# A change to a kernel

A Trainium2 kernel in raw Bass. Each change is traced through the code before it is run; then its result is given, and at the end why.

## The inputs

From the reference program:

~~~python
kernel_name = 'mk_xattn_ffn_d1_seqx_r4_57e658'
~~~

The reference program's inputs, by name, type and shape:

~~~text
x: float32 [4, 512, 256]
ctx_1024: float32 [4, 1601, 256]
L0_xattn_Wq: float32 [256, 256]
L0_xattn_bq: float32 [256]
L0_xattn_Wk: float32 [256, 256]
L0_xattn_bk: float32 [256]
L0_xattn_Wv: float32 [256, 256]
L0_xattn_bv: float32 [256]
L0_xattn_Wo: float32 [256, 256]
L0_xattn_bo: float32 [256]
L0_ffn_gate_w: float32 [8, 256]
L0_ffn_w_up: float32 [8, 768, 256]
L0_ffn_w_down: float32 [8, 256, 384]
L0_ffn_sg_gate: float32 [384, 256]
L0_ffn_sg_up: float32 [384, 256]
L0_ffn_sg_down: float32 [256, 384]
~~~

## The kernel

This version passes the check below. Parts that the changes do not touch are left out, as marked.

~~~python
from contextlib import ExitStack
import concourse.bass as bass
from concourse import mybir
P = 128
F32 = mybir.dt.float32
F32R = mybir.dt.float32r
BF16 = mybir.dt.bfloat16
I32 = mybir.dt.int32
ALU = mybir.AluOpType
ACT = mybir.ActivationFunctionType
AX = mybir.AxisListType
NUM_HEADS = 16
# ... lines 13 to 15 left out
DMA = 16
def build(nc, x, ctxT, wqT, bq, wkT, bk, wvT, bv, woT, bo, gwT, wupT, wdnT, sgT, suT, sdT, out):
    B, S, D = x.shape
    H = NUM_HEADS
    DK = D // H
    HG = P // 32
    NG = H // HG
    HH = P // DK
    C = D // P
    QT = S // P
    N = B * S
    T = N // P
    E = gwT.shape[1]
    HALF = sgT.shape[1]
    M = HALF // P
# ... lines 31 to 39 stand in the diff
    ROWS = DK * len(Q_PART)
    assert S == 512 and D == 256 and H == 2 * HH and ROWS == 96
    with ExitStack() as ctx:
        def sb(name, shape, dt=F32):
# ... lines 44 to 52 stand in the diff
        xs_all = sb("x_res", [P, T, D])
        wdn = sb("w_down", [P, M, E * D])
        wsg = sb("w_sg", [P, C, HALF])
        wsu = sb("w_su", [P, C, HALF])
        wsd = sb("w_sd", [P, M, D])
        gw = sb("gate_w", [P, C, E])
        ident = sb("ident", [P, P])
        identb = sb("identb", [P, P], BF16)
# ... lines 61 to 73 stand in the diff
        mean = sb("mean", [P, T])
        rstd = sb("rstd", [P, T])
        std = sb("std", [P, T])
        credit = sb("credit", [P, 2])
        KB = 256
        REGION = 140 * KB
        with nc.sbuf_tensor("attention", [P, REGION], F32) as attention:
            pass
        MOE = 39 * KB
# ... lines 83 to 89 stand in the diff
        with nc.sbuf_tensor("wup", [P, C, E * 2 * HALF], F32) as wup:
            pass
        wup_lo = sb("wup_lo", [P, C, E * 2 * HALF], F32R)
        region, size, used = [attention], [REGION], [0]
        def part(words):
            lo = used[0]
            used[0] += words
            assert used[0] <= size[0], used[0] / KB
            return region[0][:, lo:lo + words]
# ... lines 99 to 119 left out
        wq = part(C * D).rearrange("p (c n) -> p c n", c=C)
        wk = part(C * D).rearrange("p (c n) -> p c n", c=C)
        wv = part(C * D).rearrange("p (c n) -> p c n", c=C)
        wo = part(C * D).rearrange("p (c n) -> p c n", c=C)
        bv_bc = part(D)
        bo_bc = part(D)
# ... lines 126 to 135 stand in the diff
        TE = T * E
        parts_of(moe, C * N)
        e_x = part(2 * D).rearrange("p (a d) -> p a d", a=2)
        e_sg = part(2 * HALF).rearrange("p (a d) -> p a d", a=2)
# ... lines 140 to 148 stand in the diff
        lg, io, io8, oh1, oh2, ra, rb, rslot = (te() for _ in range(8))
        selb = part(TE // 2).bitcast(BF16).rearrange("p (t e) -> p t e", e=E)
        m1, m2, i1, i2, dl, ex, sm = (part(T) for _ in range(7))
        k128 = part(E * T).rearrange("p (e k) -> p e k", e=E)
        upto = part(E * E).rearrange("p (a b) -> p a b", a=E)
        tot, tiles_of, ends, base = (part(E) for _ in range(4))
        ee = part(E * E).rearrange("p (a b) -> p a b", a=E)
# ... lines 156 to 167 stand in the diff
            ("val_ready", "part1_ready", "rem_ready", "part2_ready", "parts_ready"))
        rows_in = [sem("rows_in0"), sem("rows_in1")]
        mpart_step, mparts_ready, max_in = (sem(n) for n in
            ("mpart_step", "mparts_ready", "max_in"))
        bo_added = sem("bo_added")
        pv_full, pv_free = sem("pv_full"), sem("pv_free")
        a_full, a_free, b_full, b_free = sem("a_full"), sem("a_free"), sem("b_full"), sem("b_free")
# ... lines 175 to 192 stand in the diff
            return 1 if k < 2 else min(HG, 512 // (S - k * P))
        R_JOBS = [(k, h, heads_in_pair(k)) for k in range(QT - 1, -1, -1) for h in range(0, HG, heads_in_pair(k))]
        A_GRP = len(R_JOBS)
# ... lines 196 to 207 left out
        assert [n for kind, n in SLOT if kind == "R"] == list(range(A_GRP))
        assert [n for kind, n in SLOT if kind == "S"] == list(range(S_N))
# ... lines 210 to 217 left out
        assert B == 4
        assert A_PER % 2 == 0 and B_PER % 3 == 0 and B_SLOT % 3 == 0
        def bank(par):
            return Bk[:, (par - B) % 3, :]
# ... lines 222 to 228 stand in the diff
        block = ctx.enter_context(nc.Block())
        @block.sync
        def _(sp):
            x_t = x.rearrange("b (k p) d -> b p k d", p=P)
            def load_x(b):
                sp.dma_start(xs_all[:, b * QT:(b + 1) * QT, :], x_t[b]).then_inc(ld_x[b], DMA)
            def load_ctx(b, done):
                sp.dma_start(cT[:, :, b * S:(b + 1) * S],
                             ctxT[b].rearrange("(c p) n -> p c n", p=P)[:, :, 0:S]).then_inc(done, DMA)
# ... lines 238 to 252 left out
            def stack(half, u):
                for a, (dst, order) in enumerate(((qstack, Q_PART), (kstack, K_PART))):
                    sp.wait_ge(parts_ready, 2 * u + a + 1)
                    for j, part_of in enumerate(order):
                        sp.dma_start(dst[DK * j:DK * (j + 1), half, :, :],
                                     parts[:, a, part_of, :]).then_inc(rows_in[half], DMA)
            def max_rows(g, n):
                sp.wait_ge(b_free, n + 1)
                h = g % 2 * HG
# ... lines 262 to 271 stand in the diff
                if not final:
                    sp.wait_ge(a_full, A_PRO + b * A_PER - 1)
                    sp.dma_start(cV, ctxT[bass.ds(b + 1, 1)].rearrange("o (c p) n -> p (o c) n", p=P)[:, :, 0:S]
# ... lines 275 to 281 stand in the diff
                if final:
# ... lines 283 to 339 stand in the diff
            g.memset(ident[:], 0.0).then_inc(pads, 1)
            pool.wait_ge(pads, 1)
            g.affine_select(out=ident[:], in_=ident[:], compare_op=ALU.not_equal, fill=1.0, base=0,
                            pattern=[[-1, P]], channel_multiplier=1).then_inc(consts, 1)
# ... lines 344 to 348 left out
            g.affine_select(out=identb[:], in_=identb[:], compare_op=ALU.not_equal, fill=1.0, base=0,
                            pattern=[[-1, P]], channel_multiplier=1).then_inc(consts, 1)
            g.affine_select(out=maskb[:], in_=maskb[:], compare_op=ALU.is_ge, fill=MASKED, base=0,
                            pattern=[[-1, P]], channel_multiplier=1).then_inc(consts, 1)
            g.affine_select(out=beforeb[:], in_=beforeb[:], compare_op=ALU.is_ge, fill=1.0, base=0,
                            pattern=[[-1, P]], channel_multiplier=1).then_inc(consts, 1)
            pool.wait_ge(consts, 4)
            g.memset(kstack[ROWS:P], 1.0).then_inc(fills, 1)
# ... lines 357 to 365 stand in the diff
            pool.wait_ge(xs_ready, B)
            g.tensor_tensor(xs_all[:], xs_all[:],
                            bo_bc.rearrange("p (o d) -> p o d", o=1).to_broadcast([P, T, D]),
                            ALU.add).then_inc(bo_added, 1)
            def pool_turn(signal, count):
                pool.wait_ge(signal, count)
                pool.sem_inc(pool_turns)
            def remainders(u):
                for a in range(2):
                    pool_turn(part1_ready, 2 * u + a + 1)
                    g.tensor_tensor(rem[:, a, :], val[:, a, :], parts[:, a, 0, :], ALU.subtract).then_inc(rem_ready, 1)
            def part3(u):
                for a in range(2):
                    pool_turn(part2_ready, 2 * u + a + 1)
                    g.tensor_tensor(parts[:, a, 2, :], rem[:, a, :], parts[:, a, 1, :],
                                    ALU.subtract).then_inc(parts_ready, 1)
            def mask_group(n, last=False, split=None):
                if split is not None:
                    remainders(split)
                for k in range(QT):
# ... lines 386 to 390 left out
                    g.affine_select(out=diag, in_=diag, compare_op=ALU.is_ge, fill=0.0, base=0,
                                    pattern=[[0, HG], [1, P]], channel_multiplier=-1).then_inc(p_masked, 1)
# ... lines 393 to 399 left out
            g.iota(io, [[0, T], [1, E]], base=0, channel_multiplier=0,
                   allow_small_or_imprecise_dtypes=True).then_inc(rconsts, 1)
            g.iota(io8, [[0, T], [1, E]], base=E, channel_multiplier=0,
                   allow_small_or_imprecise_dtypes=True).then_inc(rconsts, 1)
            g.iota(k128, [[0, E], [P, T]], base=0, channel_multiplier=0,
                   allow_small_or_imprecise_dtypes=True).then_inc(rconsts, 1)
            g.iota(tio, [[1, NT], [0, E]], base=0, channel_multiplier=0,
                   allow_small_or_imprecise_dtypes=True).then_inc(rconsts, 1)
            g.memset(upto, 1.0).then_inc(rconsts, 1)
# ... lines 409 to 434 stand in the diff
            def ln_transposes(b):
                pe.wait_ge(xs_ready, b + 1)
                for c in range(C):
                    for j in range(QT):
                        last = tr(Bk[:, 2 * LN_PAIR[b] + c, j * P:(j + 1) * P],
                                  xs[b % 2][:, j, c * P:(c + 1) * P], ident[:])
                last.then_inc(b_full, 1)
            def rowmax_scores(g, j, n, par):
# ... lines 443 to 446 left out
                for i in range(heads):
                    h = g % 2 * HG + h0 + i
                    dst = pair(A, par)[:, i // in_bank, i % in_bank * w:(i % in_bank + 1) * w]
# ... lines 450 to 470 left out
            def probs_v(g, count, k):
                if k == 0:
                    pe.wait_ge(pv_free, count)
                pe.wait_ge(p_masked, count * QT + k + 1)
# ... lines 475 to 508 left out
            pe.wait_ge(fills, 3)
# ... lines 510 to 520 left out
            def slot(g, count, n_b, par_b, rows=None, projection=None, wait_rows=None,
# ... lines 522 to 528 left out
                for kind, j in SLOT:
# ... lines 530 to 533 left out
                    elif kind == "S":
                        if j == 0:
                            pe.wait_ge(max_in, DMA * (count + 1))
# ... lines 537 to 543 left out
            def ln2_transposes(b):
                pe.wait_ge(xs_ready, B + b + 1)
# ... lines 546 to 551 left out
            def logits(b):
                if b == 0:
                    pe.wait_ge(ld_moe, DMA * (4 + M))
# ... lines 555 to 567 left out
            def batch(b, final):
                n_a, par_a = A_PRO + b * A_PER, A_PRO
                n_b, par_b = B_ATT + b * B_PER, B_ATT
                count = b * NG
# ... lines 572 to 577 left out
                for g in range(1, NG):
# ... lines 579 to 581 left out
                    rows = None if final and g == 3 else (n_a, par_a)
                    slot(g, count + g, n_b, par_b, rows, projection, wait_rows)
# ... lines 584 to 597 left out
                pe.wait_ge(pv_free, count + NG)
# ... lines 599 to 626 left out
                for k in range(QT):
                    for c in range(C):
                        last = mm(pair(A, par_a)[:, k // 2, (k % 2) * D:(k % 2 + 1) * D],
                                  attnT[:, c, k * P:(k + 1) * P], wo[:, c, :], start=c == 0, stop=c == C - 1)
                last.then_inc(a_full, 1)
                if not final:
                    pe.wait_ge(a_free, n_a)
# ... lines 634 to 643 stand in the diff
                    last.then_inc(s_up, 1)
            def shared_down(b):
                pe.wait_ge(s_yfree, b + 1)
                for m in range(M):
                    pe.wait_ge(s_h, b * M + m + 1)
                    for j in range(QT):
                        last = mm(Bk[:, 2 + j // 2, (j % 2) * D:(j % 2 + 1) * D], sg[:, m, j * P:(j + 1) * P],
                                  wsd[:, m, :], start=m == 0 and j % 2 == 0, stop=m == M - 1,
                                  skip_group_check=True)
                last.then_inc(s_y, 1)
# ... lines 654 to 664 left out
            rank = Bk[:, 2, 0:TE].rearrange("p (t e) -> p t e", e=E)
            mm(rank, beforeb[:], selb, start=True, stop=False, skip_group_check=True)
            for s in range(1, T):
                mm(rank[:, s:T, :], onesb[:], selb[:, 0:T - s, :], start=False, stop=s == T - 1,
                   skip_group_check=True)
            for t in range(T):
# ... lines 671 to 679 stand in the diff
                for c in range(C):
                    last = tr(Bk[:, 0, c * P:(c + 1) * P], e_x[:, a, c * P:(c + 1) * P], ident[:])
                last.then_inc(e_xt, 1)
            def expert(t):
                return pe.value_load(expert_of[0:1, bass.ds(t, 1)], min_val=0, max_val=E - 1)
            def up(t, a, e):
                pe.wait_ge(e_xTr, t + 1)
                for i in range(2):
                    for c in range(C):
                        cols = bass.ds(e * (2 * HALF) + i * HALF, HALF)
                        dst = A[:, 2 * a + i, 0:HALF]
# ... lines 691 to 699 left out
            def down(t, a, e, load=None):
                pe.wait_ge(e_hTr, t + 1)
                pe.wait_ge(e_yr, t + 1)
                for m in range(M):
                    last = mm(Bk[:, 2, 0:D], e_hT[:, a, m, :], wdn[:, m, bass.ds(e * D, D)],
                              start=m == 0, stop=m == M - 1)
                    if m == 1 and load is not None:
                        e_next = expert(load)
# ... lines 708 to 713 stand in the diff
            pe.wait_ge(e_in[1], DMA)
            pe.wait_ge(e_xTr, 1)
            rows_t(1)
# ... lines 717 to 723 stand in the diff
            with pe.Fori(0, (NT - 3) // 2) as i:
                t = 2 * i + 1
                for a in (1, 0):
                    pe.wait_ge(e_hTr, t)
                    hidden_t(t, a)
                    e_down = expert(t - 1)
                    pe.wait_ge(e_in[a], DMA * (i + (2 if a else 3)))
# ... lines 731 to 734 left out
            e_last = [expert(t) for t in range(NT - 3, NT)]
            pe.wait_ge(e_hTr, NT - 2)
            hidden_t(NT - 2, 1)
            down(NT - 3, 0, e_last[0])
            pe.wait_ge(e_hTr, NT - 1)
# ... lines 740 to 750 stand in the diff
            def deviations(i, lo, hi):
                act.wait_ge(ln_step, 5 * (i + 1))
# ... lines 753 to 764 left out
            def ln_copy(b):
                act.wait_ge(b_full, LN_JOB[b] + 1)
                copy(xnT[:, :, b * S:(b + 1) * S], pair(Bk, LN_PAIR[b])).then_inc(b_free, 1)
# ... lines 768 to 790 left out
            def ln2_copies(b):
                for c in range(C):
                    n = B_LN2[b] + c
                    act.wait_ge(b_full, n + 1)
                    copy(xn2T[:, c, b * S:(b + 1) * S], bank(n)).then_inc(b_free, 1)
            def p_v(g, count):
                act.wait_ge(pv_full, count + 1)
                copy(oT[:, g, :], pv_bank).then_inc(pv_free, 1)
            def batch(b, final):
                n, par = B_ATT + b * B_PER, B_ATT
                n_a = A_PRO + b * A_PER
                count = b * NG
# ... lines 803 to 833 left out
            ln2_copies(2)
            logits_copy(0)
# ... lines 836 to 855 stand in the diff
                act.wait_ge(e_xt, t + 1)
                copy(e_xT_hi[:, a], Bk[:, 0, 0:C * P].rearrange("p (c n) -> p c n", c=C)).then_inc(e_xhi, 1)
            def silu(t, a):
                act.wait_ge(e_up, t + 1)
                nc.scalar.activation(e_sg[:, a, :], A[:, 2 * a, 0:HALF], ACT.Silu).then_inc(e_sgr, 1)
            def hidden_t(t, a):
                act.wait_ge(e_ht, t + 1)
                copy(e_hT[:, a], Bk[:, 1, 0:M * P].rearrange("p (c n) -> p c n", c=M)).then_inc(e_hTr, 1)
# ... lines 864 to 870 left out
            with act.Fori(0, (NT - 3) // 2) as i:
# ... lines 872 to 875 left out
                hidden_t(t + 1, 0)
                rows_t(t + 3, 0)
# ... lines 878 to 885 stand in the diff
            def moments(i, lo, hi, seen):
                me, mo, qe, qo = (stats[:, lo:hi, k] for k in (1, 4, 2, 5))
                mean_, a, c = mean[:, lo:hi], st_a[:, lo:hi], st_c[:, lo:hi]
                dve.wait_ge(st_done, seen)
                v.tensor_tensor(mean_, me, mo, ALU.add).then_inc(ln_step, 1)
                v.tensor_tensor(c, qe, qo, ALU.add).then_inc(ln_step, 1)
                v.tensor_tensor(a, me, mo, ALU.subtract).then_inc(ln_step, 1)
                dve.wait_ge(ln_step, 5 * i + 3)
                v.scalar_tensor_tensor(out=a, in0=a, scalar=0.25, in1=a, op0=ALU.mult,
                                       op1=ALU.mult).then_inc(ln_step, 1)
                v.tensor_scalar(mean_, mean_, 0.5, None, ALU.mult).then_inc(mean_done, 1)
                v.tensor_scalar(c, c, 1.0 / D, EPS, ALU.mult, ALU.add).then_inc(mean_done, 1)
                dve.wait_ge(ln_step, 5 * i + 4)
                dve.wait_ge(mean_done, 3 * i + 2)
                v.tensor_tensor(a, a, c, ALU.add).then_inc(ln_step, 1)
# ... lines 901 to 909 left out
            def statistics(b):
                dve.wait_ge(ld_x[b], DMA)
                for j in range(QT):
                    v.bn_stats(stats[:, b * QT + j, :], xs_all[:, b * QT + j, :]).then_inc(st_done, 1)
# ... lines 914 to 919 left out
            def remainders(u):
                for a in range(2):
                    dve.wait_ge(part1_ready, 2 * u + a + 1)
                    v.tensor_tensor(rem[:, a, :], val[:, a, :], parts[:, a, 0, :], ALU.subtract).then_inc(rem_ready, 1)
# ... lines 924 to 930 left out
            normalised(0, lambda j: xs[0][:, j:j + 1, :]).then_inc(xs_ready, 1)
# ... lines 932 to 936 left out
            def add_v(n, par):
# ... lines 938 to 940 left out
                v.tensor_tensor(vaug[:, :, :, 0:DK], vv, bb, ALU.add).then_inc(a_free, 1)
            dve.wait_ge(fills, 3)
# ... lines 943 to 947 left out
            normalised(1, lambda j: xs[1][:, j:j + 1, :]).then_inc(xs_ready, 1)
            def rowmax(j, n, par):
                k, h, heads = R_JOBS[j]
                dve.wait_ge(a_full, n + 1)
                if k:
                    src = pair(A, par)[:, :, 0:heads // 2 * (k + 1) * P].rearrange("p a (h n) -> p a h n",
                                                                                 h=heads // 2)
                    dst = mneg[:, k, h:h + heads].rearrange("p (a h) -> p a h", a=2)
                else:
                    src = pair(A, par)[:, 0, :].rearrange("p (h n) -> p h n", h=HG)
                    dst = mneg[:, k, :]
                v.tensor_reduce(dst, src, AX.X, ALU.max, negate=True).then_inc(a_free, 1)
            def max_parts(n, g_count):
# ... lines 961 to 964 left out
                v.tensor_tensor(mrem, mneg, mparts[:, :, 0, :], ALU.subtract).then_inc(mpart_step, 1)
# ... lines 966 to 968 left out
                v.tensor_tensor(mparts[:, :, 2, :], mrem, mparts[:, :, 1, :], ALU.subtract).then_inc(mparts_ready, 1)
            for g in range(2):
# ... lines 971 to 978 left out
                if g == 0:
                    for b in range(2, B):
                        dve.wait_ge(b_full, LN_JOB[b - 2] + 1)
                        normalised(b, lambda j: xs[b % 2][:, j:j + 1, :]).then_inc(xs_ready, 1)
            def batch(b, final):
# ... lines 984 to 995 left out
                if final:
                    moments(2, 0, T - QT, 2 * T - QT)
                    normalised(0, ln2_row(0)).then_inc(xs_ready, 1)
                    normalised(1, ln2_row(1)).then_inc(xs_ready, 1)
                for i in range(2):
# ... lines 1001 to 1005 left out
                    v.tensor_tensor(attn[:, 2 * i:2 * i + 2, :].rearrange("p k (h i) -> p k h i", h=H),
                                    o[:, :, :, 0:DK],
                                    rci.rearrange("p k (h o) -> p k h o", o=1).to_broadcast([P, 2, H, DK]),
                                    ALU.mult).then_inc(a_free, 1)
# ... lines 1010 to 1013 left out
                if final:
                    normalised(2, ln2_row(2)).then_inc(xs_ready, 1)
                dve.wait_ge(a_full, n + 1)
                rows = xs_all[:, bass.ds(b * QT, QT), :]
                v.tensor_tensor(rows, pair(A, par).rearrange("p a (k d) -> p (a k) d", k=2), rows,
                                ALU.add).then_inc(a_free, 1)
                dve.wait_ge(a_free, n + 1)
                for j in range(QT):
                    v.bn_stats(stats[:, bass.ds(b * QT + j, 1), :],
                               xs_all[:, bass.ds(b * QT + j, 1), :]).then_inc(st_done, 1)
# ... lines 1024 to 1030 left out
            normalised(3, ln2_row(3)).then_inc(xs_ready, 1)
            steps = [0]
            def link(ins):
                steps[0] += 1
                ins.then_inc(route, 1)
                dve.wait_ge(route, steps[0])
# ... lines 1037 to 1048 stand in the diff
                rows = xs_all[:, bass.ds(b * QT, QT), :]
                v.tensor_tensor(rows, Bk[:, 2:4, :].rearrange("p a (k d) -> p (a k) d", k=2), rows,
                                ALU.add).then_inc(s_yfree, 1)
            link(v.tensor_reduce(m1, lg, AX.X, ALU.max))
            link(v.tensor_tensor(ra, lg, over_e(m1), ALU.is_equal))
            link(v.scalar_tensor_tensor(out=ra, in0=ra, scalar=-float(E), in1=io8, op0=ALU.mult, op1=ALU.add))
            link(v.tensor_reduce(i1, ra, AX.X, ALU.min))
            link(v.tensor_tensor(oh1, io, over_e(i1), ALU.is_equal))
            link(v.scalar_tensor_tensor(out=rb, in0=oh1, scalar=LOWEST, in1=lg, op0=ALU.mult, op1=ALU.add))
            link(v.tensor_reduce(m2, rb, AX.X, ALU.max))
            link(v.tensor_tensor(ra, rb, over_e(m2), ALU.is_equal))
            link(v.scalar_tensor_tensor(out=ra, in0=ra, scalar=-float(E), in1=io8, op0=ALU.mult, op1=ALU.add))
# ... lines 1061 to 1070 stand in the diff
            link(v.tensor_tensor(ee, tiles_of.rearrange("p (o e) -> p o e", o=1).to_broadcast([P, E, E]), upto,
# ... lines 1072 to 1094 stand in the diff
                for i in SPLIT_AT[b]:
                    dve.wait_ge(up_hi, i + 1)
                    v.tensor_tensor(piece(wup_lo, i), piece(wup, i), piece(wup_hi, i),
                                    ALU.subtract).then_inc(up_lo, 1)
            def rows_lo(t, a):
                dve.wait_ge(e_xhi, t + 1)
                v.tensor_tensor(e_xT_lo[:, a], Bk[:, 0, 0:C * P].rearrange("p (c n) -> p c n", c=C),
                                e_xT_hi[:, a], ALU.subtract).then_inc(e_xTr, 1)
# ... lines 1103 to 1119 stand in the diff
            hidden(1, 1)
            rows_lo(2, 0)
            hidden(2, 0)
# ... lines 1123 to 1161 stand in the diff
    import numpy as np
    import concourse.bacc as bacc
# ... lines 1164 to 1189 left out
~~~

## The check

Each version is built for the chip and then run in the instruction-level simulator with its race detector on. The run must end, and the outputs must be finite and agree with the reference within bounds. A version can fail by a data race, a semaphore race, a deadlock, NaN or inf, wrong values, a read of memory that it has not written, or a refusal by the build. The simulator fills memory that was never written with NaN and refuses most reads of bytes that still belong to an earlier tile.

## Change 1, to the kernel above

~~~diff
--- before.py
+++ after.py
@@ -31,9 +31,9 @@
     TOP_K = 2
     NT = (TOP_K * N + E * (P - 1)) // P
     NT += 1 - NT % 2
-    N_SHARED_1 = B - 1
-    Z = NT // (4 * (B - 1) + 1)
-    assert NT == Z * (4 * (B - 1) + 1) and M == B - 1
+    assert M == B - 1
+    NJ = TOP_K * T
+    NCOL = 5
     SCALE = float(DK) ** -0.5
     Q_PART = (0, 0, 1, 1, 0, 2)
     K_PART = (0, 1, 0, 1, 2, 0)
@@ -44,9 +44,8 @@
             return ctx.enter_context(nc.sbuf_tensor(name, shape, dt))
         def sem(name):
             return ctx.enter_context(nc.semaphore(name))
-        XW = D + 2
-        xg = nc.dram_tensor("x_by_slot", (NT * P, XW), F32, kind="Internal").ap()
-        yc = nc.dram_tensor("y_by_choice", (3 * N + P, D), F32, kind="Internal").ap()
+        xn_d = nc.dram_tensor("normed_rows", (N + P, D), F32, kind="Internal").ap()
+        acc = nc.dram_tensor("sum_rows", (N + P, D), F32, kind="Internal").ap()
         A = ctx.enter_context(nc.psum_tensor("set_a", [P, 4, 512], F32))
         Bk = ctx.enter_context(nc.psum_tensor("set_b", [P, 4, 512], F32))
         pv_bank = Bk[:, 3, :]
@@ -61,13 +60,9 @@
         maskb = sb("maskb", [P, P], BF16)
         beforeb = sb("beforeb", [P, P], BF16)
         onesb = sb("onesb", [P, P], BF16)
-        slots = sb("slots", [P, TOP_K, T], I32)
-        wts = sb("wts", [P, TOP_K, T])
         expert_of = sb("expert_of", [P, NT], I32)
-        expert_f = sb("expert_f", [P, NT])
-        e_who = sb("e_who", [P, 2, 2])
-        e_second = sb("e_second", [P, 2])
-        e_dst = sb("e_dst", [P, 2], I32)
+        token_of = sb("token_of", [P, NT], I32)
+        weight_of = sb("weight_of", [P, NT])
         stats = sb("stats", [P, T, 6])
         st_a = sb("st_a", [P, T])
         st_c = sb("st_c", [P, T])
@@ -83,7 +78,7 @@
         moe = sb("moe", [P, MOE])
         e_xT_hi = sb("e_xT_hi", [P, 2, C, P], F32R)
         e_xT_lo = sb("e_xT_lo", [P, 2, C, P], F32R)
-        ROUTER = 10 * KB
+        ROUTER = 34 * KB
         with nc.sbuf_tensor("router", [P, ROUTER], F32) as router:
             pass
         wup_hi = sb("wup_hi", [P, C, E * 2 * HALF], F32R)
@@ -126,10 +121,10 @@
         rc = part(QT * H).rearrange("p (k h) -> p k h", k=QT)
         bqc = part(2)
         bkc = part(2)
-        zeros = part(XW)
+        zeros = part(D)
         xs = [attn, attnT.rearrange("p c (k d) -> p (c k) d", d=D)]
         parts_of(moe, MOE)
-        xn2 = part(T * XW).rearrange("p (t d) -> p t d", t=T)
+        xn2 = part(T * D).rearrange("p (t d) -> p t d", t=T)
         xn2T = part(C * N).rearrange("p (c n) -> p c n", c=C)
         sg = part(M * S).rearrange("p (m n) -> p m n", m=M)
         lgT = [sg[0:E, b % M, :] for b in range(B)]
@@ -140,9 +135,6 @@
         e_h = part(2 * HALF).rearrange("p (a d) -> p a d", a=2)
         e_hT = part(2 * M * P).rearrange("p (a c n) -> p a c n", a=2, c=M)
         e_y = part(2 * D).rearrange("p (a d) -> p a d", a=2)
-        NYB = 4
-        yb = [xn2T[:, 0, a * S:(a + 1) * S].rearrange("p (k d) -> p k d", k=TOP_K) for a in range(3)]
-        yb += [xn2T[:, 1, 0:S].rearrange("p (k d) -> p k d", k=TOP_K)]
         parts_of(router, ROUTER)
         def te():
             return part(TE).rearrange("p (t e) -> p t e", e=E)
@@ -156,12 +148,28 @@
         tio = part(NT * E).rearrange("p (t e) -> p t e", e=E)
         tcmp = part(NT * E).rearrange("p (t e) -> p t e", e=E)
         tnum = part(NT)
-        slotf = part(TOP_K * T).rearrange("p (k t) -> p k t", k=TOP_K)
+        expert_f = part(NT)
+        tok = part(NT)
+        slotf = part(NJ).rearrange("p (k t) -> p k t", k=TOP_K)
+        slot_hi = part(NJ).bitcast(I32).rearrange("p (k t) -> p k t", k=TOP_K)
+        slot_lo = part(NJ).rearrange("p (k t) -> p k t", k=TOP_K)
+        own_lo = part(NJ).rearrange("p (k t) -> p k t", k=TOP_K)
+        wts = part(NJ).rearrange("p (k t) -> p k t", k=TOP_K)
+        wrem = part(NJ).rearrange("p (k t) -> p k t", k=TOP_K)
+        wpart = part(3 * NJ // 2).bitcast(BF16).rearrange("p (i k t) -> p i k t", i=3, k=TOP_K)
+        io_slot = part(P // 2).bitcast(BF16)
+        io_tile = part(NT)
+        row_of = part(NJ).rearrange("p (k t) -> p k t", k=TOP_K)
+        io_p = part(1)
+        io_np = part(1)
+        in_tile = part(NJ * NT // 2).bitcast(BF16).rearrange("p (j t) -> p j t", j=NJ)
+        at_slot = part(NJ * P // 2).bitcast(BF16).rearrange("p (j i) -> p j i", j=NJ)
+        at_tile = part(NJ * NCOL * NT // 2).bitcast(BF16).rearrange("p (j c t) -> p j c t", j=NJ, c=NCOL)
         ld_x = [sem(f"ld_x{b}") for b in range(B)]
         ld_k, ld_q, ld_ctx, ld_v, ld_o, ld_cv, ld_moe, ld_up = (sem(n) for n in
             ("ld_k", "ld_q", "ld_ctx", "ld_v", "ld_o", "ld_cv", "ld_moe", "ld_up"))
-        xg_zeroed = sem("xg_zeroed")
         consts, pads, fills, pad_rows = sem("consts"), sem("pads"), sem("fills"), sem("pad_rows")
+        xn_stored, acc_stored = sem("xn_stored"), sem("acc_stored")
         st_done, ln_step, std_ready, xs_ready = sem("st_done"), sem("ln_step"), sem("std_ready"), sem("xs_ready")
         mean_done = sem("mean_done")
         val_ready, part1_ready, rem_ready, part2_ready, parts_ready = (sem(n) for n in
@@ -175,18 +183,16 @@
         p_masked, rc_ready, pool_turns = sem("p_masked"), sem("rc_ready"), sem("pool_turns")
         lt_full, lt_read, lg_read, logits_full, route, d_ready, ex_ready, sel_ready = (sem(n) for n in
             ("lt_full", "lt_read", "lg_read", "logits_full", "route", "d_ready", "ex_ready", "sel_ready"))
-        rank_full, slots_ready = sem("rank_full"), sem("slots_ready")
-        rconsts, scattered, experts_known = sem("rconsts"), sem("scattered"), sem("experts_known")
+        rank_full, rank_read = sem("rank_full"), sem("rank_read")
+        rconsts, experts_known = sem("rconsts"), sem("experts_known")
+        hot_built, hot_full, lists_ready = sem("hot_built"), sem("hot_full"), sem("lists_ready")
         s_up, s_sg, s_h, s_y, s_yfree = (sem(n) for n in ("s_up", "s_sg", "s_h", "s_y", "s_yfree"))
         e_in = [sem("e_in0"), sem("e_in1")]
-        who_in = [sem("who_in0"), sem("who_in1")]
-        second, dst_ready = sem("second"), sem("dst_ready")
-        e_out = [sem("e_out0"), sem("e_out1")]
+        added = sem("added")
         up_hi, up_lo, wts_ready, e_xhi = (sem(n) for n in ("up_hi", "up_lo", "wts_ready", "e_xhi"))
         e_xt, e_xTr, e_up, e_sgr, e_hr, e_ht, e_hTr, e_yf, e_yr = (sem(n) for n in
             ("e_xt", "e_xTr", "e_up", "e_sgr", "e_hr", "e_ht", "e_hTr", "e_yf", "e_yr"))
-        y_in = [sem(f"y_in{i}") for i in range(NYB)]
-        comb1, comb2, stored = sem("comb1"), sem("comb2"), sem("stored")
+        stored = sem("stored")
         def heads_in_pair(k):
             return max(2, min(HG, 1024 // ((k + 1) * P)) & ~1)
         def heads_in_bank(k):
@@ -222,7 +228,7 @@
         def pair(bank_set, n):
             return bank_set[:, n % 2 * 2:n % 2 * 2 + 2, :]
         SPLITS = 8
-        SPLIT_AT = [range(0, 4), range(4, SPLITS)] + [()] * (N_SHARED_1 - 2)
+        SPLIT_AT = [(), (), range(0, 4), range(4, SPLITS)]
         def piece(w, i):
             cut = C * E * 2 * HALF // SPLITS
             return w[:].rearrange("p c n -> p (c n)")[:, i * cut:(i + 1) * cut]
@@ -262,10 +268,6 @@
                 sp.dma_start(qstack[ROWS:ROWS + 3, g // 2, h:h + HG, :], mrows[0:3 * HG, :]).then_inc(max_in, DMA)
             stack(0, 0)
             stack(1, 1)
-            def zero_rows(piece):
-                sp.dma_start(xg[bass.ds(piece * Z * P, Z * P), :].rearrange("(t p) d -> p t d", p=P),
-                             zeros.rearrange("p (o d) -> p o d", o=1).to_broadcast([P, Z, XW])
-                             ).then_inc(xg_zeroed, DMA)
             max_rows(0, MAX_0)
             def batch(b, final):
                 n_b = B_ATT + b * B_PER
@@ -275,7 +277,6 @@
                                  ).then_inc(ld_cv, DMA)
                 max_rows(2, n_b + MAX_AT)
                 if not final:
-                    zero_rows(4 * b + 1)
                     sp.wait_ge(b_full, n_b + B_SLOT)
                     stack(0, 2 * b + 2)
                 max_rows(3, n_b + B_SLOT + MAX_AT)
@@ -283,57 +284,34 @@
                     for w, w_dram in ((wsg, sgT), (wsu, suT), (wsd, sdT), (gw, gwT)):
                         sp.dma_start(w[:], w_dram.rearrange("(c p) n -> p c n", p=P)).then_inc(ld_moe, DMA)
                 else:
-                    zero_rows(4 * b + 2)
-                    zero_rows(4 * b + 3)
                     max_rows(0, n_b + 2 * B_SLOT + MAX_AT)
-                    zero_rows(4 * b + 4)
                     sp.wait_ge(b_full, n_b + 3 * B_SLOT)
                     stack(1, 2 * b + 3)
                     max_rows(1, n_b + 3 * B_SLOT + MAX_AT)
                     sp.dma_start(wdn[:, bass.ds(b, 1), :], wdnT[bass.ds(b * P, P)].rearrange("p (o n) -> p o n", o=1)
                                  ).then_inc(ld_moe, DMA)
-            sp.wait_ge(pad_rows, 1)
-            zero_rows(0)
+            sp.wait_ge(fills, 3)
+            for rows in (xn_d, acc):
+                sp.dma_start(rows[N:N + P, :], zeros).then_inc(pad_rows, DMA)
             max_rows(1, B_GRP0 + MAX_AT)
             with sp.Fori(0, B - 1) as b:
                 batch(b, False)
             batch(B - 1, True)
+            def rows_of(dram, b):
+                return dram[b * S:(b + 1) * S].rearrange("(k p) d -> p k d", p=P)
+            for b in range(B - 1):
+                sp.wait_ge(xs_ready, B + b + 1)
+                sp.dma_start(rows_of(xn_d, b), xn2[:, b * QT:(b + 1) * QT, :]).then_inc(xn_stored, DMA)
             sp.wait_ge(a_free, A_ALL)
             for c in range(C):
                 sp.dma_start(wup[:, c, :], wupT[c * P:(c + 1) * P]).then_inc(ld_up, DMA)
-            xg_t = xg.rearrange("(t p) d -> t p d", p=P)
-            sp.wait_ge(scattered, DMA * TOP_K * T)
-            for a in range(2):
-                sp.dma_start(e_x[:, a, :], xg_t[a][:, 0:D]).then_inc(e_in[a], DMA)
-            for a in range(2):
-                sp.dma_start(e_who[:, a, :], xg_t[a][:, D:XW]).then_inc(who_in[a], DMA)
-            for t in range(2, 5):
-                sp.wait_ge(e_xt, t - 1)
-                sp.dma_start(e_x[:, t % 2, :], xg_t[t][:, 0:D]).then_inc(e_in[t % 2], DMA)
-            with sp.Fori(0, (NT - 5) // 2) as i:
-                for a in (1, 0):
-                    t = 2 * i + (1 if a else 2)
-                    sp.wait_ge(e_xt, t + 3)
-                    sp.dma_start(e_x[:, a, :], xg[bass.ds((t + 4) * P, P), 0:D]).then_inc(e_in[a], DMA)
-                    sp.wait_ge(dst_ready, t)
-                    sp.dma_start(e_who[:, 1 - a, :], xg[bass.ds((t + 1) * P, P), D:XW]).then_inc(who_in[1 - a], DMA)
-            for t in range(NT - 3, NT):
-                sp.wait_ge(dst_ready, t - 1)
-                sp.dma_start(e_who[:, t % 2, :], xg_t[t][:, D:XW]).then_inc(who_in[t % 2], DMA)
-            def results_in(t):
-                sp.dma_start(yb[t % NYB], yc[0:TOP_K * N].rearrange("(k t p) d -> t p k d", k=TOP_K, p=P)[t]
-                             ).then_inc(y_in[t % NYB], DMA)
-            for a in range(2):
-                sp.wait_ge(e_out[a], DMA * ((NT - a + 1) // 2))
-            o_t = out.rearrange("b (k p) d -> (b k) p d", p=P)
-            for t in range(NYB):
-                results_in(t)
-            for t in range(T):
-                sp.wait_ge(comb2, t + 1)
-                sp.dma_start(o_t[t], xs_all[:, t, :]).then_inc(stored, DMA)
-                if t + NYB < T:
-                    results_in(t + NYB)
-            sp.wait_ge(stored, DMA * T)
+            for b in range(B):
+                sp.wait_ge(s_yfree, b + 2)
+                sp.dma_start(rows_of(acc, b), xs_all[:, b * QT:(b + 1) * QT, :]).then_inc(acc_stored, DMA)
+            sp.wait_ge(added, DMA * NT)
+            sp.dma_start(out.rearrange("b (k p) d -> (b k) (p d)", p=P),
+                         acc[0:N].rearrange("(t p) d -> t (p d)", p=P)).then_inc(stored, DMA)
+            sp.wait_ge(stored, DMA)
         @block.gpsimd
         def _(pool):
             g = nc.gpsimd
@@ -357,9 +335,6 @@
             pool.wait_ge(fills, 1)
             g.memset(zeros, 0.0).then_inc(fills, 1)
             g.memset(vaug, 1.0).then_inc(fills, 1)
-            pool.wait_ge(fills, 2)
-            g.iota(zeros[:, D:D + 1], [[0, 1]], base=2 * N, channel_multiplier=1,
-                   allow_small_or_imprecise_dtypes=True).then_inc(pad_rows, 1)
             g.memset(credit[:, 0:1], 0.0).then_inc(s_yfree, 1)
             g.memset(credit[:, 1:2], 0.0).then_inc(e_yr, 1)
             pool.wait_ge(ld_o, DMA * 2)
@@ -409,26 +384,35 @@
             pool.wait_ge(rconsts, 5)
             g.affine_select(out=upto, in_=upto, compare_op=ALU.is_ge, fill=0.0, base=0,
                             pattern=[[1, E], [-1, E]], channel_multiplier=0).then_inc(rconsts, 1)
-            g.iota(xn2[:, :, D:D + 1], [[P, T], [0, 1]], base=0, channel_multiplier=1,
-                   allow_small_or_imprecise_dtypes=True).then_inc(rconsts, 1)
-            pool.wait_ge(rconsts, 7)
-            pool.wait_ge(xg_zeroed, DMA * (NT // Z))
-            pool.wait_ge(slots_ready, TOP_K)
-            for t in range(T):
-                for k in range(TOP_K):
-                    g.indirect_dma_start(xg, bass.IndirectOffsetOnAxis(slots[:, k, t:t + 1], 0),
-                                         xn2[:, t, :], None).then_inc(scattered, DMA)
-            def rows_out(t, a, before):
-                if before is not None:
-                    pool.wait_ge(*before)
-                pool.wait_ge(dst_ready, t + 1)
+            def count(dst, pattern, base, per_partition):
+                g.iota(dst, pattern, base=base, channel_multiplier=per_partition,
+                       allow_small_or_imprecise_dtypes=True).then_inc(rconsts, 1)
+            count(io_slot, [[1, P]], 0, 0)
+            count(io_tile, [[1, NT]], 0, 0)
+            count(row_of, [[0, TOP_K], [P, T]], -N, 0)
+            count(io_p, [[0, 1]], 0, 1)
+            count(io_np, [[0, 1]], N, 1)
+            pool.wait_ge(pad_rows, 2 * DMA)
+            pool.wait_ge(xn_stored, DMA * B)
+            pool.wait_ge(lists_ready, 1)
+            def rows_in_tile(t):
+                g.indirect_dma_start(e_x[:, t % 2, :], None, xn_d,
+                                     bass.IndirectOffsetOnAxis(token_of[:, t:t + 1], 0)).then_inc(e_in[t % 2], DMA)
+            def add_rows(t):
+                pool.wait_ge(added, DMA * t)
                 pool_turn(e_yr, t + 2)
-                g.indirect_dma_start(yc, bass.IndirectOffsetOnAxis(e_dst[:, a:a + 1], 0),
-                                     e_y[:, a, :], None).then_inc(e_out[a], DMA)
-            rows_out(0, 0, None)
-            with pool.Fori(0, (NT - 1) // 2) as i:
-                rows_out(2 * i + 1, 1, (e_out[0], DMA * (i + 1)))
-                rows_out(2 * i + 2, 0, (e_out[1], DMA * (i + 1)))
+                g.indirect_dma_start(acc, bass.IndirectOffsetOnAxis(token_of[:, t:t + 1], 0),
+                                     e_y[:, t % 2, :], None, compute_op=ALU.add).then_inc(added, DMA)
+            for t in range(3):
+                if t > 1:
+                    pool_turn(e_xt, t - 1)
+                rows_in_tile(t)
+            pool.wait_ge(acc_stored, DMA * B)
+            for t in range(NT):
+                if t + 3 < NT:
+                    pool_turn(e_xt, t + 2)
+                    rows_in_tile(t + 3)
+                add_rows(t)
         @block.tensor
         def _(pe):
             mm, tr = nc.tensor.matmul, nc.tensor.transpose
@@ -634,10 +618,13 @@
             with pe.Fori(0, B - 1) as b:
                 batch(b, False)
             batch(B - 1, True)
-            gu = [(A[:, 0, :], A[:, 1, :]), (A[:, 2, :], A[:, 3, :]), (Bk[:, 0, :], Bk[:, 1, :])]
+            gu = [(A[:, 0, :], A[:, 1, :]), (A[:, 2, :], A[:, 3, :])]
             def shared_up(b, lo=0, hi=M):
                 for m in range(lo, hi):
-                    for w, dst in zip((wsg, wsu), gu[m]):
+                    n = b * M + m
+                    if n > 1:
+                        pe.wait_ge(s_h, n - 1)
+                    for w, dst in zip((wsg, wsu), gu[n % 2]):
                         for c in range(C):
                             last = mm(dst, w[:, c, m * P:(m + 1) * P], xn2T[:, c, bass.ds(b * S, S)],
                                       start=c == 0, stop=c == C - 1)
@@ -671,9 +658,16 @@
                 last = mm(Bk[:, 3, 0:E], onesb[:], selb[:, t, :], start=t == 0, stop=t == T - 1)
             last.then_inc(rank_full, 1)
             shared_up(0, 1)
-            pe.wait_ge(slots_ready, TOP_K)
+            pe.wait_ge(rank_read, 2)
             shared_down(0)
-            for b in range(1, N_SHARED_1):
+            shared_up(1)
+            pe.wait_ge(hot_built, 1)
+            for j in range(NJ):
+                last = mm(Bk[:, 0, 0:NCOL * NT], at_slot[:, j, :],
+                          at_tile[:, j, :, :].rearrange("p c t -> p (c t)"), start=j == 0, stop=j == NJ - 1)
+            last.then_inc(hot_full, 1)
+            shared_down(1)
+            for b in range(2, B):
                 shared_up(b)
                 shared_down(b)
             def rows_t(a):
@@ -708,6 +702,7 @@
                 last.then_inc(e_yf, 1)
                 return e_next if load is not None else None
             pe.wait_ge(up_lo, SPLITS)
+            pe.wait_ge(s_h, B * M)
             pe.wait_ge(experts_known, 1)
             pe.wait_ge(e_in[0], DMA)
             rows_t(0)
@@ -717,7 +712,7 @@
             up(0, 0, expert(0))
             up(1, 1, expert(1))
             hidden_t(0, 0)
-            pe.wait_ge(s_yfree, N_SHARED_1 + 1)
+            pe.wait_ge(s_yfree, B + 1)
             pe.wait_ge(e_in[0], 2 * DMA)
             rows_t(0)
             up(2, 0, expert(2))
@@ -740,11 +735,6 @@
             hidden_t(NT - 1, 0)
             down(NT - 2, 1, e_last[1])
             down(NT - 1, 0, e_last[2])
-            pe.wait_ge(e_hTr, NT)
-            pe.wait_ge(e_yr, NT + 1)
-            for b in range(N_SHARED_1, B):
-                shared_up(b)
-                shared_down(b)
         @block.scalar
         def _(act):
             copy = lambda o, i: nc.scalar.activation(o, i, ACT.Copy)
@@ -836,20 +826,23 @@
             logits_copy(1)
             deviations(3, T - QT, T)
             logits_copy(2)
+            act.wait_ge(xs_ready, 2 * B)
+            nc.scalar.dma_start(xn_d[(B - 1) * S:N].rearrange("(k p) d -> p k d", p=P),
+                                xn2[:, (B - 1) * QT:T, :]).then_inc(xn_stored, DMA)
             ln2_copies(3)
             logits_copy(3)
             act.wait_ge(d_ready, 1)
             nc.scalar.activation(ex, dl, ACT.Exp).then_inc(ex_ready, 1)
-            gate = [A[:, 0, :], A[:, 2, :], Bk[:, 0, :]]
+            gate = [A[:, 0, :], A[:, 2, :]]
             def shared_silu(b):
                 for m in range(M):
                     act.wait_ge(s_up, b * M + m + 1)
-                    nc.scalar.activation(sg[:, m, :], gate[m], ACT.Silu).then_inc(s_sg, 1)
-            for b in range(N_SHARED_1):
+                    nc.scalar.activation(sg[:, m, :], gate[(b * M + m) % 2], ACT.Silu).then_inc(s_sg, 1)
+            for b in range(B):
                 shared_silu(b)
-                if b == 0:
+                if b == 1:
                     act.wait_ge(ld_up, DMA * C)
-                    act.wait_ge(wts_ready, 1)
+                    act.wait_ge(lists_ready, 1)
                 for i in SPLIT_AT[b]:
                     copy(piece(wup_hi, i), piece(wup, i)).then_inc(up_hi, 1)
             def rows_t(t, a):
@@ -878,8 +871,6 @@
                 silu(t + 3, 0)
             hidden_t(NT - 2, 1)
             hidden_t(NT - 1, 0)
-            for b in range(N_SHARED_1, B):
-                shared_silu(b)
         @block.vector
         def _(dve):
             v = nc.vector
@@ -1037,12 +1028,12 @@
             def over_e(col):
                 return col.rearrange("p (t o) -> p t o", o=1).to_broadcast([P, T, E])
             dve.wait_ge(logits_full, 1)
-            dve.wait_ge(rconsts, 6)
+            dve.wait_ge(rconsts, 11)
             v.tensor_copy(lg, A[:, 2, 0:TE].rearrange("p (t e) -> p t e", e=E)).then_inc(lg_read, 1)
             dve.wait_ge(lg_read, 1)
             def shared_h(b, m):
                 dve.wait_ge(s_sg, b * M + m + 1)
-                up_ = (A[:, 1, :], A[:, 3, :], Bk[:, 1, :])[m]
+                up_ = (A[:, 1, :], A[:, 3, :])[(b * M + m) % 2]
                 v.tensor_tensor(sg[:, m, :], up_, sg[:, m, :], ALU.mult).then_inc(s_h, 1)
             def shared_y(b):
                 dve.wait_ge(s_y, b + 1)
@@ -1061,10 +1052,11 @@
             link(v.tensor_reduce(i2, ra, AX.X, ALU.min))
             link(v.tensor_tensor(oh2, io, over_e(i2), ALU.is_equal))
             v.tensor_tensor(dl, m2, m1, ALU.subtract).then_inc(d_ready, 1)
-            link(v.tensor_copy(xn2[:, :, D + 1:D + 2], i1.rearrange("p (t o) -> p t o", o=1)))
             v.tensor_tensor(selb, oh1, oh2, ALU.add).then_inc(sel_ready, 1)
+            shared_h(0, 0)
             dve.wait_ge(rank_full, 1)
-            link(v.tensor_copy(tot, Bk[:, 3, 0:E]))
+            v.tensor_copy(tot, Bk[:, 3, 0:E]).then_inc(rank_read, 1)
+            dve.wait_ge(rank_read, 1)
             link(v.tensor_tensor(k128, tot.rearrange("p (e o) -> p e o", o=1).to_broadcast([P, E, T]), k128,
                                  ALU.is_gt))
             link(v.tensor_reduce(tiles_of, k128, AX.X, ALU.add))
@@ -1072,23 +1064,60 @@
                                  ALU.mult))
             link(v.tensor_reduce(ends, ee, AX.X, ALU.add))
             link(v.tensor_tensor(base, ends, tiles_of, ALU.subtract))
-            link(v.scalar_tensor_tensor(
+            v.scalar_tensor_tensor(
                 out=rslot, in0=base.rearrange("p (o e) -> p o e", o=1).to_broadcast([P, T, E]), scalar=float(P),
-                in1=Bk[:, 2, 0:TE].rearrange("p (t e) -> p t e", e=E), op0=ALU.mult, op1=ALU.add))
+                in1=Bk[:, 2, 0:TE].rearrange("p (t e) -> p t e", e=E), op0=ALU.mult, op1=ALU.add
+                ).then_inc(rank_read, 1)
+            dve.wait_ge(rank_read, 2)
             link(v.tensor_tensor(tcmp, ends.rearrange("p (o e) -> p o e", o=1).to_broadcast([P, NT, E]), tio,
                                  ALU.is_le))
             link(v.tensor_reduce(tnum, tcmp, AX.X, ALU.add))
-            link(v.tensor_scalar(expert_f[:], tnum, float(E - 1), None, ALU.min))
-            v.tensor_copy(expert_of[:], expert_f[:]).then_inc(experts_known, 1)
+            link(v.tensor_scalar(expert_f, tnum, float(E - 1), None, ALU.min))
+            v.tensor_copy(expert_of[:], expert_f).then_inc(experts_known, 1)
             for k, oh in enumerate((oh1, oh2)):
                 link(v.tensor_tensor(oh, oh, rslot, ALU.mult))
                 link(v.tensor_reduce(slotf[:, k, :], oh, AX.X, ALU.add))
-                v.tensor_copy(slots[:, k, :], slotf[:, k, :]).then_inc(slots_ready, 1)
+            shared_h(0, 1)
+            link(v.tensor_scalar(slot_hi, slotf, 1.0 / P, -0.5 + 0.5 / P, ALU.mult, ALU.add))
+            link(v.scalar_tensor_tensor(out=slot_lo, in0=slot_hi, scalar=-float(P), in1=slotf,
+                                        op0=ALU.mult, op1=ALU.add))
+            v.tensor_scalar(own_lo, slot_lo, -1.0, io_p, ALU.mult, ALU.add)
+            def per_row(col):
+                return col.rearrange("p k (t o) -> p (k t) o", o=1).to_broadcast([P, NJ, NT])
+            link(v.tensor_tensor(in_tile, per_row(slot_hi),
+                                 io_tile.rearrange("p (o t) -> p o t", o=1).to_broadcast([P, NJ, NT]),
+                                 ALU.is_equal))
+            v.tensor_tensor(at_tile[:, :, 0, :], in_tile, per_row(row_of), ALU.mult)
+            v.tensor_tensor(at_tile[:, :, 1, :], in_tile, per_row(own_lo), ALU.mult)
+            shared_h(0, 2)
             dve.wait_ge(ex_ready, 1)
             link(v.tensor_scalar(sm, ex, 1.0, None, ALU.add))
             link(v.reciprocal(wts[:, 0, :], sm))
-            v.tensor_tensor(wts[:, 1, :], ex, wts[:, 0, :], ALU.mult).then_inc(wts_ready, 1)
-            for b in range(N_SHARED_1):
+            link(v.tensor_tensor(wts[:, 1, :], ex, wts[:, 0, :], ALU.mult))
+            link(v.tensor_copy(wpart[:, 0], wts))
+            link(v.tensor_tensor(wrem, wts, wpart[:, 0], ALU.subtract))
+            link(v.tensor_copy(wpart[:, 1], wrem))
+            link(v.tensor_tensor(wpart[:, 2], wrem, wpart[:, 1], ALU.subtract))
+            for i in range(3):
+                v.tensor_tensor(at_tile[:, :, 2 + i, :], in_tile, per_row(wpart[:, i]), ALU.mult)
+            shared_y(0)
+            def hot_slots(js):
+                for j in js:
+                    k, t = divmod(j, T)
+                    last = v.tensor_scalar(at_slot[:, j, :], io_slot, slot_lo[:, k, t:t + 1], None, ALU.is_equal)
+                return last
+            hot_slots(range(0, T))
+            shared_h(1, 0)
+            hot_slots(range(T, NJ)).then_inc(hot_built, 1)
+            shared_h(1, 1)
+            shared_h(1, 2)
+            dve.wait_ge(hot_full, 1)
+            lists = Bk[:, 0, 0:NCOL * NT].rearrange("p (c t) -> p t c", c=NCOL)
+            link(v.tensor_reduce(tok, lists[:, :, 0:2], AX.X, ALU.add))
+            v.tensor_reduce(weight_of[:], lists[:, :, 2:NCOL], AX.X, ALU.add)
+            v.tensor_scalar(token_of[:], tok, io_np, None, ALU.add).then_inc(lists_ready, 1)
+            shared_y(1)
+            for b in range(2, B):
                 for m in range(M):
                     shared_h(b, m)
                 shared_y(b)
@@ -1103,17 +1132,12 @@
             def hidden(t, a):
                 dve.wait_ge(e_sgr, t + 1)
                 v.tensor_tensor(e_h[:, a, :], A[:, 2 * a + 1, 0:HALF], e_sg[:, a, :], ALU.mult).then_inc(e_hr, 1)
-            def result(t, a, i, wait=True):
+            def result(t, a, wait=True):
                 if wait:
-                    dve.wait_ge(e_out[a], DMA * i)
-                dve.wait_ge(who_in[a], DMA * (i + 1))
-                v.tensor_scalar(e_second[:, a:a + 1], e_who[:, a, 1:2], expert_f[:, bass.ds(t, 1)], float(N),
-                                ALU.not_equal, ALU.mult).then_inc(second, 1)
-                dve.wait_ge(second, t + 1)
-                v.tensor_tensor(e_dst[:, a:a + 1], e_second[:, a:a + 1], e_who[:, a, 0:1],
-                                ALU.add).then_inc(dst_ready, 1)
+                    dve.wait_ge(added, DMA * (t - 1))
                 dve.wait_ge(e_yf, t + 1)
-                v.tensor_copy(e_y[:, a, :], Bk[:, 2, 0:D]).then_inc(e_yr, 1)
+                v.tensor_scalar(e_y[:, a, :], Bk[:, 2, 0:D], weight_of[:, bass.ds(t, 1)], None,
+                                ALU.mult).then_inc(e_yr, 1)
             rows_lo(0, 0)
             rows_lo(1, 1)
             hidden(0, 0)
@@ -1123,39 +1147,17 @@
             def pair_of_tiles(i, wait):
                 t = 2 * i + 1
                 rows_lo(t + 2, 1)
-                result(t - 1, 0, i, wait)
+                result(t - 1, 0, wait)
                 hidden(t + 2, 1)
                 rows_lo(t + 3, 0)
-                result(t, 1, i, wait)
+                result(t, 1, wait)
                 hidden(t + 3, 0)
             pair_of_tiles(0, False)
             with dve.Fori(1, (NT - 3) // 2) as i:
                 pair_of_tiles(i, True)
-            result(NT - 3, 0, (NT - 3) // 2)
-            result(NT - 2, 1, (NT - 3) // 2)
-            result(NT - 1, 0, (NT - 1) // 2)
-            def combine(t):
-                dve.wait_ge(y_in[t % NYB], DMA * (t // NYB + 1))
-                row = xs_all[:, t, :]
-                v.scalar_tensor_tensor(out=row, in0=yb[t % NYB][:, 0, :], scalar=wts[:, 0, t:t + 1], in1=row,
-                                       op0=ALU.mult, op1=ALU.add).then_inc(comb1, 1)
-                dve.wait_ge(comb1, t + 1)
-                v.scalar_tensor_tensor(out=row, in0=yb[t % NYB][:, 1, :], scalar=wts[:, 1, t:t + 1], in1=row,
-                                       op0=ALU.mult, op1=ALU.add).then_inc(comb2, 1)
-            t = 0
-            for b in range(N_SHARED_1, B):
-                for m in range(M):
-                    shared_h(b, m)
-                    combine(t)
-                    combine(t + 1)
-                    t += 2
-            for t in range(t, N_SHARED_1 * QT):
-                combine(t)
-            for b in range(N_SHARED_1, B):
-                shared_y(b)
-            dve.wait_ge(s_yfree, B + 1)
-            for t in range(N_SHARED_1 * QT, T):
-                combine(t)
+            result(NT - 3, 0)
+            result(NT - 2, 1)
+            result(NT - 1, 0)
 def kernel(x, ctx_1024, L0_xattn_Wq, L0_xattn_bq, L0_xattn_Wk, L0_xattn_bk, L0_xattn_Wv, L0_xattn_bv,
            L0_xattn_Wo, L0_xattn_bo, L0_ffn_gate_w, L0_ffn_w_up, L0_ffn_w_down, L0_ffn_sg_gate,
            L0_ffn_sg_up, L0_ffn_sg_down):
~~~

### Trace

1. Hunks, in order.
   - Constants: NJ = 2T and NCOL = 5 appear, the Z tiling goes.
   - DRAM: `xn_d` and `acc` ([N+P, D]) replace `xg` and `yc`.
   - SBUF: slot, who and dst tensors go; `token_of` and `weight_of` arrive. ROUTER is 34 KB, and xn2 narrows to D.
   - Router parts: one-hot tensors and iotas. Semaphores follow.
   - SPLIT_AT moves to batches 2 and 3.
   - sync: pad rows, xn_d and acc stores, one output copy.
   - gpsimd: gathers and accumulate-scatters.
   - tensor: shared FFN with `shared_up` only in A banks, all four batches first, and 32 one-hot matmuls into Bk bank 0.
   - scalar: one store, new gates.
   - vector: list building, weighted results, no combine.

2. Sizes. The old assertion NT = 13Z with E = 8 gives NT = 5112//128 = 39. Then T = 16, NJ = 32, M = 3. Router words: 2151 up to `tnum`, 110 for `expert_f`, `tok`, `slotf`, 160 for five NJ arrays, 48 wpart, 64+39+32+2 iotas, 624 in_tile, 2048 at_slot, 3120 at_tile. The sum is 8398 against 34*256 = 8704, so it fits. The region layout is moe 39, e_xT 4, wup_hi 48, wup_lo 48 = 139 KiB, and router (34) lies under wup_hi. moe holds 16+16+6 = 38 KB.

3. Does wup_hi overwrite live router data? ACT copies begin in b = 2, after `act.wait_ge(lists_ready, 1)`. The DVE instruction carrying it is the last router read, and `dve.wait_ge(hot_full, 1)` precedes it, so PE has read at_slot and at_tile. `weight_of` and `token_of` live outside the router. Closed.

4. Do the lists decode? For slot 128h+l, slotf/128 - 0.5 + 1/256 lies within h ± 0.4961, so rounding to nearest gives h. The Trainium skill does not say how the float-to-int write rounds; nearest makes it right. slot_lo = l. Column 0 carries 128t - 2048, a multiple of 128 exact in bf16, and column 1 carries p - l, also exact. At output partition i = l the sum is 128t - N + p - i. Adding io_np = N + i gives 128t + p. An empty slot gives N + i, a zero pad row, with weight 0. Indices within one tile are distinct, because a token's two experts differ and pads differ by i, which meets the unique-index rule for scatters in the Trainium skill's DMA page.

5. Are the one-hot inputs ready? rconsts counts 5 + 1 + 5 = 11, matching `dve.wait_ge(rconsts, 11)`. own_lo has no increment, but the next link waits on a later Vector instruction, and that queue is strict FIFO. The at_tile writes precede the instruction that increments hot_built. Three bf16 parts hold wts nearly to fp32. at_slot is [128,128] bf16, the output 195 columns, within one bank.

6. Bank hazards in the shared FFN. n = b*3+m uses A[0,1] or A[2,3]; n = 2 waits s_h 1, n = 5 waits s_h 4, the last n = 11 waits s_h 10. Each means the multiply of n-2 is done, which follows its silu. sg is rewritten by silu only after s_up of that batch, issued after the previous shared_down on PE, whose matmuls complete in order. Bk banks 2 and 3: shared_down(0) waits rank_read 2, after both DVE reads. Bk bank 0: its hot matmuls follow hot_built, itself after logits_full; its next writer, rows_t, waits up_lo 8, which DVE issues after reading lists. down waits s_yfree 5.

7. Can the interleave deadlock? DVE does shared_h(0,0) after sel_ready, so PE reaches rank and then n = 2. PE at n = 5 needs shared_h(1,0); DVE reaches it after shared_y(0), which needs shared_down(0), already issued. Then hot_built is raised, n = 4 and 5 are consumed, and PE runs hot matmuls. ACT waits lists_ready only after shared_silu(1), which DVE needs no more. Closed.

8. Stores. SP's three plus ACT's one xn_stored increments reach 64 = DMA*B; ACT waits xs_ready 8. e_x aliases xn2 but the gathers wait for the full 64. pad_rows reaches 32, with `sp.wait_ge(fills, 3)` covering zeros. acc stores wait s_yfree b+2: the credit precedes shared_down(0), so that count proves shared_y(b). The first add waits acc_stored 64.

9. Expert pipeline. Tile t uses e_x[t%2]. Gather 2 waits e_xt 1, gather 3 waits e_xt 2, gather 38 (t = 35) waits e_xt 37: each means tile t-2 was transposed. Adds are serial through `pool.wait_ge(added, DMA*t)`, as read-modify-write needs. result(2) waits added 16, freeing e_y[0]; result(38) waits 16*37, so add 36 has ended. The PE loop at t needs gather t+2, issued in Pool step t-1 ahead of add t-1 and after add t-2, whose result comes from down(t-2) one step earlier on PE. Pool step 2 needs tile 3 transposed, which PE does in its first loop trip. No cycle, given that left-out lines 731 to 734 do the transpose before or beside that down.

10. Output copy: waits added 16*39, then 16 rows of 32768 floats, DRAM to DRAM, evenly divisible. The `stored` wait is a single DMA.

11. Do new iotas hit live attention data? io_slot onward sits at router words 2469 to 2606, beyond earlier iotas. The wait ahead of them is in left-out lines 393 to 399, so it cannot be settled; the earlier iotas already reach 1800 words into the same region. DVE's larger tensors are written only after logits_full.

12. Operands: DVE reads one PSUM tensor per instruction, GpSimd none, and accumulation is issued from GpSimd as required. The riskiest access is the accumulating scatter into acc, closed by acc_stored and the serial added wait. Residual doubt is the rounding of slot_hi and the unseen Pool wait. The forecast is a pass.

Verdict before the run: it passes the check (chance of passing: 77 in 100).

### Result

The version passed the check. It also gave the right result on a Trainium2 chip.

## Why change 1 passed

A near version deadlocked:

~~~text
DeadlockException: Deadlock detected!
simulate(): machine quiescent with 17 timeline(s) still parked — deadlock:
  core 0 I-231: parked on SemWait { wait: SyncWait { sync_type: semaphore, id: 165, ant_name: Some("added"), wait_mode: sem_ge_imm, wait_value: Some(624), wait_reg: None }, receive_overhead_ns: 0 }
  core 0 I-2558: parked on SemWait { wait: SyncWait { sync_type: semaphore, id: 164, ant_name: Some("e_in1"), wait_mode: sem_ge_reg, wait_value: None, wait_reg: Some("PE_tmp_2555") }, receive_overhead_ns: 29 }
[cut]
~~~

From that version to this one:

~~~diff
--- before.py
+++ after.py
@@ -404,11 +404,13 @@
                 g.indirect_dma_start(acc, bass.IndirectOffsetOnAxis(token_of[:, t:t + 1], 0),
                                      e_y[:, t % 2, :], None, compute_op=ALU.add).then_inc(added, DMA)
-            for t in range(2):
+            for t in range(3):
+                if t > 1:
+                    pool_turn(e_xt, t - 1)
                 rows_in_tile(t)
             pool.wait_ge(acc_stored, DMA * B)
             for t in range(NT):
-                if t + 2 < NT:
-                    pool_turn(e_xt, t + 1)
-                    rows_in_tile(t + 2)
+                if t + 3 < NT:
+                    pool_turn(e_xt, t + 2)
+                    rows_in_tile(t + 3)
                 add_rows(t)
         @block.tensor
~~~

The easiest place to break is the cycle between Pool and PE in the expert loop. PE, at `t = 2 * i + 1` and `a = 1`, waits `pe.wait_ge(e_in[a], DMA * (i + (2 if a else 3)))`, which is the gather of tile t+2. `e_down = expert(t - 1)` just before it suggests that down(t-1) follows in the left-out lines.

Pool is one queue, and `pool_turn(e_yr, t + 2)` holds it in `add_rows(t)` until tile t's result exists. In the near version tile 3 is gathered in Pool step 1, behind `add_rows(0)`. That add needs down(0), while PE first wants tile 3: `e_in[1]` at 32. The message shows this wait: I-2558 parked on `e_in1` with a PE register value. I-231, waiting for `added` at 624 = 16*39, is most likely SP's wait before the output copy, a victim. The message does not print Pool's wait, so that leg is likely.

Here `rows_in_tile(t + 3)` stands before `add_rows(t)`. Tile 3 is issued in step 0 on `e_xt` 2, before add 0, and the last, tile 38, in step 35 on `e_xt` 37. Each gather that PE wants is thus queued before the add that depends on PE's next down. The rule is in-order waiting on each engine's stream, read from the code; the message shows PE's side of it.

The trace in hindsight. The forecast was right. Step 9 decided it: it places gather t+2 "in Pool step t-1 ahead of add t-1", exactly what the near version lacks. That step leaned on left-out lines 731 to 734 for the transpose and the down; the clean run settles the deadlock doubt. Step 4's guess at rounding to nearest is borne out by the right values, in the simulator and on the chip. Step 11's unseen Pool wait showed no race in the simulator; the one right chip result fits but does not prove its order.

To carry over. When gathers and result scatters share one in-order queue, list for each gather the scatter ahead of it and check that the consumer engine does not wait for that gather before producing what the scatter needs.
